# Routed-row dispatch: later send steps, a second outbox for the drain groups, and a shorter drain

A Trainium2 kernel in raw Bass, reviewed for correctness before it was run.

## The reference

~~~python
import numpy as np
import jax
import jax.numpy as jnp
def _softmax(x, axis=-1):
    return jax.nn.softmax(x, axis=axis)
def _gelu(x):
    return jax.nn.gelu(x, approximate=True)
def _silu(x):
    return jax.nn.silu(x)
def _sigmoid(x):
    return jax.nn.sigmoid(x)
def _layernorm(x, axis=-1, eps=1e-05):
    m = jnp.mean(x, axis=axis, keepdims=True)
    v = jnp.var(x, axis=axis, keepdims=True)
    return (x - m) / jnp.sqrt(v + eps)
def _scatter_add(tgt, idx, src, axis=0):
    return tgt.at[idx].add(src)
def _segment_sum(src, seg, n):
    return jax.ops.segment_sum(src, seg, n)
kernel_name = 'mk_flamingo_gated_d1_seqx_r8_e5e71d'
def setup_inputs(seed: int=0):
    np.random.seed(seed)
    _w = jnp.asarray
    def _rec_inputs():
        import jax
        import jax.numpy as jnp
        _rk = jax.random.key(seed)
        x = 2.818e-05 + 1 * jax.random.normal(jax.random.fold_in(_rk, 1), (32, 128, 128), jnp.float32)
        _lenS = 128 - jax.random.randint(jax.random.fold_in(_rk, 7), (32,), 0, max(1, 128 // 4) + 1, jnp.int32)
        _lenS2 = 128 - jax.random.randint(jax.random.fold_in(_rk, 8), (32,), 0, max(1, 128 // 4) + 1, jnp.int32)
        _ctx_2048P = jax.random.normal(jax.random.fold_in(_rk, 11), (32, 16, 256), jnp.float32)
        _ctx_2048c = jax.random.dirichlet(jax.random.fold_in(_rk, 511), 0.3 * jnp.ones((16,), jnp.float32), (32, 128))
        _ctx_2048t = jnp.einsum('bsk,bkd->bsd', _ctx_2048c, _ctx_2048P)
        _ctx_2048t = _ctx_2048t * jax.lax.rsqrt(jnp.mean(jnp.square(_ctx_2048t)) + 1e-12) * 0.953939
        ctx_2048 = -0.000125008 + 0.999885 * (_ctx_2048t + 0.3 * jax.random.normal(jax.random.fold_in(_rk, 611), (32, 128, 256), jnp.float32))
        _validS = jnp.arange(128)[None, :] < _lenS[:, None]
        _validS2 = jnp.arange(128)[None, :] < _lenS2[:, None]
        _causal = jnp.tril(jnp.ones((128, 128), dtype=bool))
        mask_BxS2_fk1 = jnp.where(jnp.broadcast_to(_validS2[:, :], (32, 128)), 1.0, 0.0).astype(jnp.float32)
        _g = jax.random.normal(jax.random.fold_in(_rk, 9001), (2, 1), jnp.float32)
        _g = jnp.sign(_g) * jnp.maximum(jnp.abs(_g), 1.0) + (_g == 0) * 1.0
        g_xattn = _g[0]
        g_ffn = _g[1]
        return (x, ctx_2048, mask_BxS2_fk1, g_xattn, g_ffn)
    x, ctx_2048, mask_BxS2_fk1, g_xattn, g_ffn = _rec_inputs()
    def _L0_xattn_setup():
        import jax, jax.numpy as jnp
        import numpy as np
        B, S, T = (32, 64, 64)
        SRC_SIZE, TGT_SIZE, OUT_SIZE, NUM_HEAD = (256, 128, 128, 8)
        HEAD_DIM = OUT_SIZE // NUM_HEAD
        key = jax.random.key(seed)
        ks = jax.random.split(key, 12)
        src = jax.random.normal(ks[0], (B, S, SRC_SIZE), dtype=jnp.float32)
        tgt = jax.random.normal(ks[1], (B, T, TGT_SIZE), dtype=jnp.float32)
        src_mask = (jax.random.uniform(ks[2], (B, S)) > 0.3).astype(jnp.float32)
        src_mask = src_mask.at[:, 0].set(1.0)
        tgt_mask = (jax.random.uniform(ks[3], (B, T)) > 0.3).astype(jnp.float32)
        tgt_mask = tgt_mask.at[:, 0].set(1.0)
        def lin(k, out_f, in_f):
            return jax.random.normal(k, (out_f, in_f), dtype=jnp.float32) / np.sqrt(in_f)
        W_src = lin(ks[4], 2 * OUT_SIZE, SRC_SIZE)
        b_src = jnp.zeros((2 * OUT_SIZE,), jnp.float32)
        W_tgt = lin(ks[5], OUT_SIZE, TGT_SIZE)
        b_tgt = jnp.zeros((OUT_SIZE,), jnp.float32)
        W_out = lin(ks[6], OUT_SIZE, OUT_SIZE + TGT_SIZE)
        b_out = jnp.zeros((OUT_SIZE,), jnp.float32)
        return {'src': src, 'tgt': tgt, 'src_mask': src_mask, 'tgt_mask': tgt_mask, 'W_src': W_src, 'b_src': b_src, 'W_tgt': W_tgt, 'b_tgt': b_tgt, 'W_out': W_out, 'b_out': b_out}
    _L0_xattn_all = _L0_xattn_setup()
    _L0_xattn_in = {k: v for k, v in _L0_xattn_all.items() if k in ('W_src', 'b_src', 'W_tgt', 'b_tgt', 'W_out', 'b_out')}
    del _L0_xattn_all
    def _L0_ffn_setup():
        import jax, jax.numpy as jnp
        import numpy as np
        B, S, D, H, E = (2, 256, 128, 512, 8)
        key = jax.random.key(seed)
        k0, k1, k2, k3 = jax.random.split(key, 4)
        x = jax.random.normal(k0, (B, S, D), dtype=jnp.float32)
        router_w = jax.random.normal(k1, (E, D), dtype=jnp.float32) * 0.02
        w1 = jax.random.normal(k2, (E, D, H), dtype=jnp.float32) * 0.02
        w2 = jax.random.normal(k3, (E, H, D), dtype=jnp.float32) * 0.02
        return {'x': x, 'router_w': router_w, 'w1': w1, 'w2': w2}
    _L0_ffn_all = _L0_ffn_setup()
    _L0_ffn_in = {k: v for k, v in _L0_ffn_all.items() if k in ('router_w', 'w1', 'w2')}
    del _L0_ffn_all
    return {'x': x, 'ctx_2048': ctx_2048, 'mask_BxS2_fk1': mask_BxS2_fk1, 'g_xattn': g_xattn, 'g_ffn': g_ffn, 'L0_xattn_W_src': _L0_xattn_in['W_src'], 'L0_xattn_b_src': _L0_xattn_in['b_src'], 'L0_xattn_W_tgt': _L0_xattn_in['W_tgt'], 'L0_xattn_b_tgt': _L0_xattn_in['b_tgt'], 'L0_xattn_W_out': _L0_xattn_in['W_out'], 'L0_xattn_b_out': _L0_xattn_in['b_out'], 'L0_ffn_router_w': _L0_ffn_in['router_w'], 'L0_ffn_w1': _L0_ffn_in['w1'], 'L0_ffn_w2': _L0_ffn_in['w2']}
def reference(x, ctx_2048, mask_BxS2_fk1, g_xattn, g_ffn, L0_xattn_W_src, L0_xattn_b_src, L0_xattn_W_tgt, L0_xattn_b_tgt, L0_xattn_W_out, L0_xattn_b_out, L0_ffn_router_w, L0_ffn_w1, L0_ffn_w2):
    import jax
    import jax.numpy as jnp
    def _L0_xattn_ref(src, tgt, src_mask, tgt_mask, W_src, b_src, W_tgt, b_tgt, W_out, b_out):
        import jax, jax.numpy as jnp
        import numpy as np
        B, S, T = (32, 64, 64)
        SRC_SIZE, TGT_SIZE, OUT_SIZE, NUM_HEAD = (256, 128, 128, 8)
        HEAD_DIM = OUT_SIZE // NUM_HEAD
        b, s, _ = src.shape
        t = tgt.shape[1]
        src_trans = jnp.einsum('bsf,of->bso', src, W_src) + b_src
        tgt_trans = jnp.einsum('btf,of->bto', tgt, W_tgt) + b_tgt
        src_trans = src_trans * src_mask[:, :, None]
        tgt_trans = tgt_trans * tgt_mask[:, :, None]
        src_key, src_val = jnp.split(src_trans, 2, axis=2)
        k = src_key.reshape(b, s, NUM_HEAD, HEAD_DIM)
        v = src_val.reshape(b, s, NUM_HEAD, HEAD_DIM)
        q = tgt_trans.reshape(b, t, NUM_HEAD, HEAD_DIM)
        scores = jnp.einsum('bthd,bshd->bhts', q, k) / np.sqrt(HEAD_DIM)
        scores = jnp.where(src_mask[:, None, None, :] == 0, -jnp.inf, scores)
        attn = jax.nn.softmax(scores, axis=-1)
        tgt_update = jnp.einsum('bhts,bshd->bthd', attn, v).reshape(b, t, OUT_SIZE)
        cat_tgt = jnp.concatenate([tgt, tgt_update], axis=2)
        return jnp.einsum('btf,of->bto', cat_tgt, W_out) + b_out
    def _L0_ffn_ref(x, router_w, w1, w2):
        import jax, jax.numpy as jnp
        import numpy as np
        B, S, D, H, E = (2, 256, 128, 512, 8)
        b, s, d = x.shape
        e = router_w.shape[0]
        xf = x.reshape(-1, d)
        probs = jax.nn.softmax(xf @ router_w.T, axis=-1)
        topv, topi = jax.lax.top_k(probs, 2)
        topv = topv / (topv.sum(axis=-1, keepdims=True) + 1e-09)
        cw = (jax.nn.one_hot(topi, e, dtype=xf.dtype) * topv[..., None]).sum(axis=1)
        h = jax.nn.gelu(jnp.einsum('td,edh->teh', xf, w1), approximate=False)
        y = jnp.einsum('teh,ehd->ted', h, w2)
        out = jnp.einsum('te,ted->td', cw, y)
        return out.reshape(b, s, d)
    x = x + jnp.tanh(g_xattn[0]) * _L0_xattn_ref(ctx_2048, _layernorm(x, axis=-1), mask_BxS2_fk1, mask_BxS2_fk1, L0_xattn_W_src, L0_xattn_b_src, L0_xattn_W_tgt, L0_xattn_b_tgt, L0_xattn_W_out, L0_xattn_b_out)
    x = x + jnp.tanh(g_ffn[0]) * _L0_ffn_ref(_layernorm(x, axis=-1), L0_ffn_router_w, L0_ffn_w1, L0_ffn_w2)
    return x
_drawn_inputs = setup_inputs
def setup_inputs(seed=0):
    import zlib
    import numpy as np
    out = dict(_drawn_inputs(seed))
    spreads = {'L0_xattn_b_src': (0.0, 0.1), 'L0_xattn_b_tgt': (0.0, 0.769), 'L0_xattn_b_out': (0.0, 0.1)}
    factors = {}
    for name, (base, spread) in spreads.items():
        noise = np.random.default_rng([zlib.crc32(name.encode()), seed]).standard_normal(out[name].shape)
        drawn = base * np.exp(spread * noise) if base else spread * noise
        out[name] = jnp.asarray(drawn.astype(out[name].dtype))
    for name, factor in factors.items():
        out[name] = (out[name] * factor).astype(out[name].dtype)
    return out
~~~

## The kernel before

This version passed the check below.

Parts that the change does not touch are left out, as marked.

~~~python
from contextlib import ExitStack
import concourse.bass as bass
from concourse import mybir
F32 = mybir.dt.float32
BF16 = mybir.dt.bfloat16
U32 = mybir.dt.uint32
I32 = mybir.dt.int32
F32R = mybir.dt.float32r
ALU = mybir.AluOpType
ACT = mybir.ActivationFunctionType
AX = mybir.AxisListType
BATCH = 32
T = 128
D = 128
SRC = 256
FCH = SRC // 128
HEADS = 8
HD = D // HEADS
HALF = HEADS // 2
VPAD = 32
EXPERTS = 8
HID = 512
HCH = HID // 128
GROUP = 4
GROUPS = BATCH // GROUP
EPS = 1e-5
SCALE = float(HD) ** -0.5
MASKED = 1e30
LAG_PROJ = 4
LAG_SCORE = 6
LAG_PV = 7
LAG_O = 8
LAG_OUT = 3
LAG_ROUTE = 4
LAG_SEND = 5
STEADY = LAG_SEND
DRAINED = GROUPS + LAG_SEND + 1
ROW = D + 2
CAP = BATCH * T
REGION = CAP + 128
PICKS = 2 * BATCH * T
RING = 8
XRING = 4
LAG_UP = 2
LAG_HT = 3
LAG_DOWN = 4
SLOTS = -(-(PICKS // 128 + EXPERTS - 1) // RING) * RING
SPARE = SLOTS - PICKS // 128
NOWHERE = 1 << 20
W1_STEPS = range(GROUP, GROUP + EXPERTS)
def each_step(eng, body):
    for g in range(STEADY):
        for k in range(GROUP):
            body(g, k)
    with eng.Fori(STEADY, GROUPS) as g:
        for k in range(GROUP):
            body(g, k)
    for g in range(GROUPS, DRAINED):
        for k in range(GROUP):
            body(g, k)
def sequence(g, k, lag):
    n = GROUP * g + (k - lag)
    if isinstance(n, int) and not 0 <= n < BATCH:
        return None
    return n
def group(g, lag):
    n = g - lag
    if isinstance(n, int) and not 0 <= n < GROUPS:
        return None
    return n
def each_slot(eng, body):
    for r in range(RING):
        body(0, r)
    with eng.Fori(1, SLOTS // RING) as q:
        for r in range(RING):
            body(q, r)
    for r in range(LAG_DOWN):
        body(SLOTS // RING, r)
def slot_of(q, r, lag):
    j = RING * q + (r - lag)
    if isinstance(j, int) and not 0 <= j < SLOTS:
        return None
    return j
def wait(eng, sem, value):
    if not isinstance(value, int) or value > 0:
        eng.wait_ge(sem, value)
def gated_cross_attention_moe(nc, x, ctxT, mask, weights, vectors, w1, w2, ident_c, tables_c,
                              integers_c, rows, picked, out):
    with ExitStack() as stack:
        def sb(name, shape, dt=F32):
            return stack.enter_context(nc.sbuf_tensor(name, shape, dt))
        def bank(name, cols=512):
            return stack.enter_context(nc.psum_tensor(name, [128, cols], F32))
        def sem(name):
            return stack.enter_context(nc.semaphore(name))
# ... lines 96 to 101 left out
        below = tables[:, HEADS + SLOTS + EXPERTS + 128:].rearrange("p (a b) -> p a b", a=EXPERTS)
        integers = sb("integers", [128, PICKS // 128 + 2], I32)
        dest = integers[:, 0:PICKS // 128].rearrange("p (b k) -> p b k", k=2)
        padmeta = integers[:, PICKS // 128:]
        strict_b = sb("strict_b", [128, 128], BF16)
        ones_b = sb("ones_b", [128, 128], BF16)
        padrow = sb("padrow", [128, ROW])
        regions = sb("regions", [128, EXPERTS])
        wts = sb("wts", [128, FCH * SRC + D + 2 * D + 128 + 2])
# ... lines 111 to 156 left out
        rs2 = sb("rs2", [128, GROUP])
        x2n = sb("x2n", [128, GROUP, D])
        x2nT = sb("x2nT", [128, GROUP, T])
        lmax = sb("lmax", [128, GROUP])
        lcen = sb("lcen", [128, GROUP, EXPERTS])
        lexp = sb("lexp", [128, GROUP, EXPERTS])
        lsum = sb("lsum", [128, GROUP])
        linv = sb("linv", [128, GROUP])
        rprob = sb("rprob", [128, GROUP, EXPERTS])
        top = sb("top", [128, GROUP, 8])
        topi = sb("topi", [128, GROUP, 8], U32)
        topf = sb("topf", [128, GROUP, 8])
        tsum = sb("tsum", [128, GROUP])
        tinv = sb("tinv", [128, GROUP])
        tw = sb("tw", [128, GROUP])
        sel = sb("sel", [128, 2, GROUP, EXPERTS])
        sel_b = sb("sel_b", [128, GROUP, EXPERTS], BF16)
        before = sb("before", [128, EXPERTS], BF16)
        picks = sb("picks", [128, EXPERTS])
        place = sb("place", [128, GROUP, EXPERTS])
        placed = sb("placed", [128, 2, GROUP, EXPERTS])
        pos = sb("pos", [128, 2, GROUP])
        posi = sb("posi", [128, 2, GROUP], I32)
        xr = sb("xr", [128, 2, GROUP, ROW])
        total = sb("total", [128, EXPERTS])
        more = sb("more", [128, EXPERTS, BATCH])
        nslots = sb("nslots", [128, EXPERTS])
        upto = sb("upto", [128, EXPERTS, EXPERTS])
        ends = sb("ends", [128, EXPERTS])
        past = sb("past", [128, SLOTS, EXPERTS])
        gone = sb("gone", [128, SLOTS, EXPERTS])
        sexp = sb("sexp", [128, SLOTS])
        sgone = sb("sgone", [128, SLOTS])
        srow = sb("srow", [128, SLOTS])
        slot_row = sb("slot_row", [128, SLOTS], I32)
        slot_exp = sb("slot_exp", [128, SLOTS], I32)
        prow = sb("prow", [128, EXPERTS])
        pad_row = sb("pad_row", [128, EXPERTS], I32)
        w1h = sb("w1h", [128, EXPERTS, HID], F32R)
        w1l = sb("w1l", [128, EXPERTS, HID], F32R)
        xg = sb("xg", [128, RING, ROW])
        xh = sb("xh", [128, XRING, 128], F32R)
        xl = sb("xl", [128, XRING, 128], F32R)
# ... lines 200 to 251 left out
        s_on = sem("s_on")
        s_onTp = sem("s_onTp")
        s_onT = sem("s_onT")
        s_oproj = sem("s_oproj")
        s_x2 = sem("s_x2")
        s_st2 = sem("s_st2")
        s_nm2 = sem("s_nm2")
        s_ln2 = sem("s_ln2")
        s_rs2 = sem("s_rs2")
        s_x2n = sem("s_x2n")
        s_x2Tp = sem("s_x2Tp")
        s_x2nT = sem("s_x2nT")
        s_xr = sem("s_xr")
        s_lg = sem("s_lg")
        s_rt = sem("s_rt")
        s_lexp = sem("s_lexp")
        s_rank = sem("s_rank")
        s_pos = sem("s_pos")
        s_send = sem("s_send")
        s_pads = sem("s_pads")
        s_total = sem("s_total")
        s_plan = sem("s_plan")
        s_w1h = sem("s_w1h")
        s_w1l = sem("s_w1l")
        f_load = [sem(f"f_load{i}") for i in range(RING)]
        f_xT = sem("f_xT")
        f_xh = sem("f_xh")
        f_xl = sem("f_xl")
        f_up = sem("f_up")
        f_gelu = sem("f_gelu")
        f_hT = sem("f_hT")
        f_hTs = sem("f_hTs")
        f_down = sem("f_down")
        f_y = sem("f_y")
        f_send = [sem(f"f_send{i}") for i in range(RING)]
        f_settled = sem("f_settled")
        s_yb = [sem(f"s_yb{i}") for i in range(2)]
# ... lines 289 to 291 left out
        ROUTE = 23
        STATS = 2 * GROUP
        POS = 5
        SEND = 16 * 2 * GROUP
        PLAN = 16
        PAD_ROWS = 3
# ... lines 298 to 301 left out
        GT = GROUP * T
        def flat(ap):
            return ap.rearrange("p a b -> p (a b)")
        def heads(ap):
            return ap.rearrange("p (h s) -> p h s", h=HALF)
        def seqs(ap):
            return ap.rearrange("p (b s) -> p b s", b=GROUP)
        block = stack.enter_context(nc.Block())
        @block.sync
        def _(sp):
            def row_of(at, highest):
                return nc.values_load(
                    at, engines=[mybir.EngineType.SP], min_val=0, max_val=highest,
                    skip_runtime_bounds_check_because="no expert has more than CAP rows, and no "
                    "slot past an expert's last one starts behind SPARE slots of zeros")
            sp.dma_start(xs[:, 0:GROUP, :], x_v[:, 0:GROUP, :]).then_inc(s_x, 16)
# ... lines 318 to 330 left out
            sp.dma_start(w1s[:, :, :], w1.rearrange("e d h -> d e h")).then_inc(s_ffnw, 16)
            with sp.Fori(1, GROUPS) as g:
                sp.wait_ge(s_x, 16 * g)
                sp.dma_start(xs[:, bass.ds(GROUP * g, GROUP), :],
                             x_v[:, bass.ds(GROUP * g, GROUP), :]).then_inc(s_x, 16)
                for b in range(GROUP):
                    sp.wait_ge(s_proj, GROUP * g + (b - GROUP + 1))
                    sp.dma_start(ctxs[:, b, :, :],
                                 ctxT[:, bass.ds(GROUP * g + b, 1), :, :]
                                 .rearrange("p o c t -> p (o c) t")).then_inc(s_ctx[b], 16)
            for e in range(EXPERTS):
                sp.dma_start(w2s[:, e, :, :], w2[e, :, :].rearrange("(c p) d -> p c d", p=128)
                             ).then_inc(s_ffnw, 16)
            sp.wait_ge(s_pad0, 2)
            sp.dma_start(rows[EXPERTS * REGION:EXPERTS * REGION + 128 * SPARE, :]
                         .rearrange("(i p) c -> p i c", p=128),
                         padrow[:, :].unsqueeze(1).broadcast_to([128, SPARE, ROW])).then_inc(s_pads, 16)
            sp.wait_ge(s_plan, PAD_ROWS)
            for e in range(EXPERTS):
                r = row_of(pad_row[0:1, e:e + 1], EXPERTS * REGION - 128)
                sp.dma_start(rows[bass.ds(r, 128), :], padrow[:, :]).then_inc(s_pads, 16)
            sp.wait_ge(s_plan, PLAN)
            sp.wait_ge(s_pads, 16 * (1 + EXPERTS))
            sp.wait_ge(s_send, SEND * GROUPS)
            def load(j, r, first):
                at = row_of(slot_row[0:1, j:j + 1] if isinstance(j, int)
                            else slot_row[0:1, bass.ds(j, 1)], (EXPERTS + 1) * REGION - 128)
                if not first:
                    sp.wait_ge(f_send[r], 2 * (j - r))
                sp.dma_start(xg[:, r, :], rows[bass.ds(at, 128), :]).then_inc(f_load[r], 16)
            for r in range(RING):
                load(r, r, True)
            with sp.Fori(1, SLOTS // RING) as q:
                for r in range(RING):
                    load(RING * q + r, r, False)
            for r in range(RING):
                sp.wait_ge(f_send[r], 16 * (SLOTS // RING))
            for j in range(2):
                sp.dma_start(yb[:, j, :, :, :], picked_v[:, GROUP * j:GROUP * (j + 1), :, :]
                             ).then_inc(s_yb[j], 16)
            with sp.Fori(1, GROUPS // 2) as q:
                for j in range(2):
                    G = 2 * q + j
                    sp.wait_ge(s_y2, G - 1)
                    sp.dma_start(yb[:, j, :, :, :], picked_v[:, bass.ds(GROUP * G, GROUP), :, :]
                                 ).then_inc(s_yb[j], 16)
            sp.wait_ge(s_out, 16 * GROUPS)
        @block.gpsimd
        def _(pool):
# ... lines 380 to 386 left out
            def step(g, k):
                G = group(g, 0)
                if k == 1 and G is not None:
                    pool.wait_ge(s_ln1, G + 1)
                    wait(pool, s_xn, GROUP * G)
                    nc.gpsimd.tensor_tensor(rs1[:, :], ve1[:, :], minus_half[:, :],
                                            ALU.pow).then_inc(s_rs1, 1)
                if isinstance(g, int) and (g, k) == (0, 2):
                    pool.wait_ge(s_tables, 32)
                    nc.gpsimd.tensor_scalar(penalty[0:1, :], maskrow[:, :], -1.0, MASKED,
                                            ALU.add, ALU.mult).then_inc(s_pen, 1)
                G = group(g, LAG_OUT)
                if k == 2 and G is not None:
                    pool.wait_ge(s_ln2, G + 1)
                    wait(pool, s_x2n, GROUP * G)
                    nc.gpsimd.tensor_tensor(rs2[:, :], ve2[:, :], minus_half[:, :],
                                            ALU.pow).then_inc(s_rs2, 1)
                G = group(g, LAG_SEND)
                if k in (0, 1) and G is not None:
                    pool.wait_ge(s_pos, POS * G + 4)
                    pool.wait_ge(s_rt, ROUTE * G + ROUTE)
                    pool.wait_ge(s_xr, 2 * G + 2)
                    settled()
                    for b in range(GROUP):
                        nc.gpsimd.indirect_dma_start(
                            out=rows, out_offset=bass.IndirectOffsetOnAxis(ap=posi[:, k, b:b + 1], axis=0),
                            in_=xr[:, k, b, :], in_offset=None).then_inc(s_send, 16)
                n = sequence(g, k, LAG_PROJ)
                if n is not None:
                    r = (k - LAG_PROJ) % 2
                    pool.wait_ge(s_k, n + 1)
                    wait(pool, s_sc, 2 * (n - 1))
                    nc.gpsimd.tensor_tensor(
                        kblk[:, r, :, :], kT[:, r, :].unsqueeze(1).broadcast_to([128, HEADS, T]),
                        headmask.unsqueeze(2).broadcast_to([128, HEADS, T]),
                        ALU.mult).then_inc(s_kb, 1)
                G = group(g, 0)
                if k == 3 and G is not None:
                    if isinstance(g, int) and g == 0:
                        pool.wait_ge(s_setup, 2)
                    pool.wait_ge(s_xn, GROUP * G + GROUP)
                    nc.gpsimd.tensor_tensor(
                        xs[:, bass.ds(GROUP * G, GROUP), :], xs[:, bass.ds(GROUP * G, GROUP), :],
                        bout_g[:, :].unsqueeze(1).broadcast_to([128, GROUP, D]),
                        ALU.add).then_inc(s_xb, 1)
            bound = pool.to_reg(PICKS - 1)
            carriers = []
            def settled():
                carriers.append(None)
                c = len(carriers) % 32
                return nc.gpsimd.tensor_tensor(pscratch[0:1, c:c + 1], minus_half[0:1, 0:1],
                                               minus_half[0:1, 0:1], ALU.add)
            each_step(pool, step)
            def send(j, r):
                pool.wait_ge(f_y, j + 1)
                wait(pool, f_settled, j)
                settled().then_inc(f_settled, 1)
                nc.gpsimd.indirect_dma_start(
                    out=picked, out_offset=bass.IndirectOffsetOnAxis(
                        ap=xg[:, r, D + 1:D + 2].bitcast(I32), axis=0),
                    in_=yo[:, r, :], in_offset=None, bounds_check=bound,
                    oob_is_err=False).then_inc(f_send[r], 16)
            for r in range(RING):
                send(r, r)
            with pool.Fori(1, SLOTS // RING) as q:
                for r in range(RING):
                    send(RING * q + r, r)
        @block.scalar
        def _(act):
            act.wait_ge(s_wts, 32)
            nc.scalar.activation(tgates[:, :], gates[:, :], ACT.Tanh).then_inc(s_gate, 1)
            def step(g, k):
                G = group(g, LAG_ROUTE)
                if k == 2 and G is not None:
                    wait(act, s_send, SEND * G)
                    for i in range(2):
                        nc.scalar.activation(xr[:, i, :, 0:D], x2n[:, :, :], ACT.Copy).then_inc(s_xr, 1)
                n = sequence(g, k, LAG_PROJ)
                if n is not None:
                    act.wait_ge(s_xT, n + 1)
                    wait(act, s_proj, n - 1)
                    nc.scalar.activation(xnT[:, (k - LAG_PROJ) % 2, :], ps_xT[:, 0:T],
                                         ACT.Copy).then_inc(s_xnT, 1)
                G = group(g, LAG_OUT)
                if k == 0 and G is not None:
                    act.wait_ge(s_onTp, G + 1)
                    wait(act, s_oproj, G)
                    nc.scalar.activation(flat(onT[:, :, :]), ps_tail[:, :], ACT.Copy).then_inc(s_onT, 1)
                if k == 3 and G is not None:
                    act.wait_ge(s_x2Tp, G + 1)
                    wait(act, s_lg, G)
                    nc.scalar.activation(flat(x2nT[:, :, :]), ps_tail[:, :],
                                         ACT.Copy).then_inc(s_x2nT, 1)
                n = sequence(g, k, LAG_PV)
                if n is not None:
                    r = (k - LAG_PV) % 2
                    wait(act, s_pv, n - 1)
                    for h in range(2):
                        act.wait_ge(s_pT, 2 * n + (h + 1))
                        nc.scalar.activation(flat(probT[:, r, HALF * h:HALF * (h + 1), :]),
                                             ps_pT[h][:, :], ACT.Copy).then_inc(s_pTs, 1)
                n = sequence(g, k, LAG_SCORE)
                if n is not None:
                    r = (k - LAG_SCORE) % 2
                    for h in range(2):
                        act.wait_ge(s_cen, 2 * n + (h + 1))
                        p = flat(prob[:, r, HALF * h:HALF * (h + 1), :])
                        nc.scalar.activation(p, p, ACT.Exp, scale=SCALE).then_inc(s_exp, 1)
                G = group(g, LAG_ROUTE)
                if k == 2 and G is not None:
                    act.wait_ge(s_rt, ROUTE * G + 2)
                    nc.scalar.activation(flat(lexp[:, :, :]), flat(lcen[:, :, :]),
                                         ACT.Exp).then_inc(s_lexp, 1)
                if isinstance(g, int) and GROUP * g + k in W1_STEPS:
                    e = GROUP * g + k - W1_STEPS[0]
                    act.wait_ge(s_ffnw, 16)
                    nc.scalar.activation(w1h[:, e, :], w1s[:, e, :], ACT.Copy).then_inc(s_w1h, 1)
                n = sequence(g, k, LAG_PV)
                if n is not None:
                    act.wait_ge(s_pv, n + 1)
                    wait(act, s_o, n)
                    nc.scalar.activation(flat(oT[:, :, :]), ps_o[:, 0:2 * T], ACT.Copy).then_inc(s_oT, 1)
            each_step(act, step)
            def work(q, r):
                j = slot_of(q, r, 0)
                if j is not None:
                    act.wait_ge(f_xT, j + 1)
                    wait(act, f_up, j - XRING + 1)
                    nc.scalar.activation(xh[:, r % XRING, :], ps_x[r % 2][:, 0:128],
                                         ACT.Copy).then_inc(f_xh, 1)
                j = slot_of(q, r, LAG_UP)
                if j is not None:
                    i = (r - LAG_UP) % 2
                    act.wait_ge(f_up, j + 1)
                    wait(act, f_hT, j - 1)
                    nc.scalar.activation(hid[:, i, :, :], heads(ps_score[i][:, :]),
                                         ACT.Gelu).then_inc(f_gelu, 1)
            each_slot(act, work)
            for G in range(GROUPS):
                act.wait_ge(s_y2, G + 1)
                act.dma_start(out_v[:, GROUP * G:GROUP * (G + 1), :],
                              xs[:, GROUP * G:GROUP * (G + 1), :]).then_inc(s_out, 16)
        @block.vector
        def _(dve):
            carriers = []
            def settled():
                carriers.append(None)
                c = len(carriers) % 32
                nc.vector.memset(scratch[:, c:c + 1], 0.0)
            def statistics(G, s, st, mv, ve, nm, done, used):
                wait(dve, used, GROUP * G)
                settled()
                for b in range(GROUP):
                    nc.vector.bn_stats(st[:, b, :], xs[:, bass.ds(GROUP * G + b, 1), :]
                                       .rearrange("p o d -> p (o d)")).then_inc(s, 1)
                dve.wait_ge(s, STATS * G + GROUP)
# ... lines 543 to 554 left out
            def late_setup():
# ... lines 556 to 560 left out
                dve.wait_ge(s_ints, 16)
                nc.vector.tensor_copy(padrow[:, D:ROW].bitcast(I32), padmeta).then_inc(s_pad0, 1)
                nc.vector.tensor_copy(strict_b[:, :], strict).then_inc(s_late, 1)
                nc.vector.tensor_scalar(regions[:, :], iota8, float(REGION), None, ALU.mult).then_inc(s_late, 1)
                dve.wait_ge(s_late, 5)
                settled()
            def normalise(G, seqs_of, dst, nm, rs, done):
                for b in seqs_of:
                    nc.vector.tensor_scalar(
                        dst[:, b, :], xs[:, bass.ds(GROUP * G + b, 1), :].rearrange("p o d -> p (o d)"),
                        nm[:, b:b + 1], rs[:, b:b + 1], ALU.add, ALU.mult).then_inc(done, 1)
            def route(G):
# ... lines 573 to 578 left out
                logits = seqs(ps_tail[:, :])[:, :, 0:EXPERTS]
                def per_expert(ap):
                    return ap.unsqueeze(2).broadcast_to([128, GROUP, EXPERTS])
                dve.wait_ge(s_lg, G + 1)
                then(nc.vector.tensor_reduce(lmax[:, :], logits, AX.X, ALU.max))
# ... lines 584 to 595 left out
                for b in range(GROUP):
                    then(nc.vector.max(top[:, b, :], rprob[:, b, :]))
                done()
                settled()
                for b in range(GROUP):
                    then(nc.vector.max_index(topi[:, b, :], top[:, b, :], rprob[:, b, :]))
                done()
                then(nc.vector.tensor_copy(topf[:, :, :], topi[:, :, :]))
                then(nc.vector.scalar_tensor_tensor(tsum[:, :], top[:, :, 0], 1e-9, top[:, :, 1],
                                                    ALU.add, ALU.add))
                done()
                experts = iota8.unsqueeze(1).broadcast_to([128, GROUP, EXPERTS])
                wait(dve, s_pos, POS * G)
                for i in range(2):
                    then(nc.vector.tensor_tensor(sel[:, i, :, :], experts, per_expert(topf[:, :, i]),
                                                 ALU.is_equal))
                then(nc.vector.reciprocal(tinv[:, :], tsum[:, :]))
                done()
                then(nc.vector.tensor_tensor(sel_b[:, :, :], sel[:, 0, :, :], sel[:, 1, :, :], ALU.add))
                then(nc.vector.tensor_scalar(tw[:, :], tinv[:, :], tgates[:, 1:2], None, ALU.mult))
                done()
                then(nc.vector.tensor_reduce(picks[:, :], sel_b[:, :, :].rearrange("p b e -> p e b"),
                                             AX.X, ALU.add))
                wait(dve, s_send, SEND * G)
                then(nc.vector.tensor_tensor(
                    xr[:, :, :, D].rearrange("p k b -> p b k"), top[:, :, 0:2],
                    tw[:, :].unsqueeze(2).broadcast_to([128, GROUP, 2]), ALU.mult))
                then(nc.vector.tensor_copy(
                    xr[:, :, :, D + 1].bitcast(I32),
                    dest[:, bass.ds(GROUP * G, GROUP), :].rearrange("p b k -> p k b")))
                done()
                assert at[0] == ROUTE
            def position(G):
                dve.wait_ge(s_rank, G + 1)
                wait(dve, s_send, SEND * G)
                nc.vector.tensor_tensor(
                    place[:, :, :], ps_tail[:, 0:GROUP * EXPERTS].rearrange("p (b e) -> p b e", b=GROUP),
                    regions[:, :].unsqueeze(1).broadcast_to([128, GROUP, EXPERTS]),
                    ALU.add).then_inc(s_pos, 1)
                dve.wait_ge(s_pos, POS * G + 1)
                nc.vector.tensor_tensor(
                    placed[:, :, :, :], sel[:, :, :, :],
                    place[:, :, :].unsqueeze(1).broadcast_to([128, 2, GROUP, EXPERTS]),
                    ALU.mult).then_inc(s_pos, 1)
                dve.wait_ge(s_pos, POS * G + 2)
                nc.vector.tensor_reduce(pos[:, :, :], placed[:, :, :, :], AX.X, ALU.add).then_inc(s_pos, 1)
                dve.wait_ge(s_pos, POS * G + 3)
                nc.vector.tensor_copy(posi[:, :, :], pos[:, :, :]).then_inc(s_pos, 1)
                nc.vector.tensor_tensor(before[:, :], before[:, :], picks[:, :], ALU.add).then_inc(s_pos, 1)
                dve.wait_ge(s_pos, POS * G + POS)
            def plan():
                at = [0]
                def then(ins):
                    at[0] += 1
                    ins.then_inc(s_plan, 1)
                    dve.wait_ge(s_plan, at[0])
                dve.wait_ge(s_total, 1)
                then(nc.vector.tensor_copy(total[:, :], ps_tail[:, 0:EXPERTS]))
                then(nc.vector.tensor_tensor(prow[:, :], total[:, :], regions[:, :], ALU.add))
                then(nc.vector.tensor_copy(pad_row[:, :], prow[:, :]))
                then(nc.vector.tensor_scalar(srow[:, 0:BATCH], iota[:, 0:BATCH], 128.0, None, ALU.mult))
                then(nc.vector.tensor_tensor(
                    more[:, :, :], total[:, :].unsqueeze(2).broadcast_to([128, EXPERTS, BATCH]),
                    srow[:, 0:BATCH].unsqueeze(1).broadcast_to([128, EXPERTS, BATCH]), ALU.is_gt))
                then(nc.vector.tensor_reduce(nslots[:, :], more[:, :, :], AX.X, ALU.add))
                then(nc.vector.tensor_tensor(
# ... lines 662 to 679 left out
            def step(g, k):
                G = group(g, LAG_SEND)
                if k == 0 and G is not None:
                    position(G)
                G = group(g, LAG_OUT)
                if k == 2 and G is not None:
                    dve.wait_ge(s_rs2, G + 1)
                    dve.wait_ge(s_nm2, G + 1)
                    wait(dve, s_x2Tp, G)
                    wait(dve, s_xr, 2 * G)
                    normalise(G, range(GROUP), x2n, nm2, rs2, s_x2n)
                G = group(g, 0)
                if k == 2 and G is not None:
# ... lines 693 to 726 left out
                if n is not None:
                    r = (k - LAG_PROJ) % 2
                    cols = bass.ds(n * T, T)
                    if isinstance(n, int) and n in (0, GROUP):
                        dve.wait_ge(s_mask0 if n == 0 else s_mask, 16)
                    dve.wait_ge(s_proj, n + 1)
                    wait(dve, s_kb, n - 1)
# ... lines 734 to 743 left out
                    dve.wait_ge(s_xb, g)
                    x1 = xs[:, bass.ds(n, 1), :].rearrange("p o d -> p (o d)")
                    nc.vector.tensor_tensor(x1, ps_proj[:, 3 * T:4 * T], x1, ALU.add).then_inc(s_xo, 1)
                G = group(g, 0)
# ... lines 748 to 750 left out
                G = group(g, LAG_OUT)
                if k == 1 and G is not None:
                    dve.wait_ge(s_oproj, G + 1)
                    wait(dve, s_xo, GROUP * G + GROUP)
                    x4 = xs[:, bass.ds(GROUP * G, GROUP), :]
                    nc.vector.tensor_tensor(x4, seqs(ps_tail[:, :]), x4, ALU.add).then_inc(s_x2, 1)
                    dve.wait_ge(s_x2, G + 1)
                    statistics(G, s_st2, st2, mv2, ve2, nm2, (s_nm2, s_ln2), s_x2n)
                G = group(g, LAG_ROUTE)
                if k == 2 and G is not None:
                    route(G)
                G = group(g, 0)
                if k == 3 and G is not None:
                    wait(dve, s_xT, GROUP * G)
                    normalise(G, range(2, GROUP), xn, nm1, rs1, s_xn)
                if isinstance(g, int) and (g, k) == (0, 1):
                    early_setup()
                if isinstance(g, int) and (g, k) == (1, 0):
                    late_setup()
                if isinstance(g, int) and GROUP * g + k in W1_STEPS:
                    e = GROUP * g + k - W1_STEPS[0]
                    dve.wait_ge(s_w1h, e + 1)
# ... lines 773 to 798 left out
            def add_picks(q):
                for j in range(2):
                    G = 2 * q + j
                    x4 = xs[:, bass.ds(GROUP * G, GROUP), :]
                    dve.wait_ge(s_yb[j], 16 * (q + 1))
                    nc.vector.tensor_tensor(x4, x4, yb[:, j, :, 0, :], ALU.add).then_inc(s_y1, 1)
                    dve.wait_ge(s_y1, G + 1)
                    nc.vector.tensor_tensor(x4, x4, yb[:, j, :, 1, :], ALU.add).then_inc(s_y2, 1)
            with dve.Fori(0, GROUPS // 2) as q:
                add_picks(q)
        @block.tensor
        def _(pe):
            pe.wait_ge(s_ident, 16)
            def step(g, k):
# ... lines 813 to 818 left out
                G = group(g, LAG_OUT)
# ... lines 820 to 825 left out
                if k == 3 and G is not None:
                    pe.wait_ge(s_x2n, GROUP * G + GROUP)
                    wait(pe, s_rt, ROUTE * (G - 1) + 2)
                    for b in range(GROUP):
                        last = nc.tensor.transpose(ps_tail[:, b * T:(b + 1) * T], x2n[:, b, :], ident[:, :])
                    last.then_inc(s_x2Tp, 1)
                G = group(g, LAG_ROUTE)
                if k == 2 and G is not None:
                    pe.wait_ge(s_x2nT, G + 1)
                    wait(pe, s_x2, min(G + 2, GROUPS) if isinstance(G, int) else G + 2)
                    wait(pe, s_pos, POS * (G - 1) + 1)
                    for b in range(GROUP):
                        last = nc.tensor.matmul(ps_tail[:, b * 128:(b + 1) * 128], x2nT[:, b, :],
# ... lines 839 to 841 left out
                if n is not None:
                    r = (k - LAG_SCORE) % 2
                    if isinstance(n, int) and n == 0:
                        pe.wait_ge(s_pen, 1)
                    pe.wait_ge(s_q, n + 1)
                    pe.wait_ge(s_kb, n + 1)
                    for h in range(2):
# ... lines 849 to 852 left out
                        nc.tensor.matmul(ps_score[h][:, :], onesrow[:, :],
                                         penalty[:, bass.ds(n * T, T)].unsqueeze(1)
                                         .broadcast_to([128, HALF, T]),
                                         start=False, stop=True).then_inc(s_sc, 1)
                G = group(g, LAG_OUT)
                if k == 0 and G is not None:
                    pe.wait_ge(s_on, GROUP * G + GROUP)
                    wait(pe, s_x2nT, G)
                    wait(pe, s_pos, POS * (G - 2) + 1)
                    for b in range(GROUP):
                        last = nc.tensor.transpose(ps_tail[:, b * T:(b + 1) * T], on[:, b, :], ident[:, :])
# ... lines 864 to 881 left out
                if n is not None:
# ... lines 883 to 886 left out
                    wait(pe, s_xo, n)
                    if isinstance(n, int) and n == 0:
                        pe.wait_ge(s_setup, 1)
                    for c in range(FCH):
# ... lines 891 to 910 left out
                G = group(g, LAG_ROUTE)
                if k == 3 and G is not None:
                    pe.wait_ge(s_rt, ROUTE * G + 21)
                    if isinstance(G, int) and G == 0:
                        pe.wait_ge(s_late, 5)
                    pe.wait_ge(s_x2nT, min(G + 2, GROUPS) if isinstance(G, int) else G + 2)
                    nc.tensor.matmul(ps_tail[:, 0:GROUP * EXPERTS], strict_b[:, :], flat(sel_b[:, :, :]),
                                     start=True, stop=False)
# ... lines 919 to 927 left out
            each_step(pe, step)
            pe.wait_ge(s_pos, POS * GROUPS)
            nc.tensor.matmul(ps_tail[:, 0:EXPERTS], ones_b[:, :], before[:, :], start=True,
                             stop=True).then_inc(s_total, 1)
# ... lines 932 to 934 left out
            def experts_of(first, count):
                at = (slot_exp[0:1, first:first + count] if isinstance(first, int)
                      else slot_exp[0:1, bass.ds(first, count)])
                _, values = nc.values_load_multi_w_load_instructions(
                    at, engines=[mybir.EngineType.PE], min_val=0, max_val=EXPERTS - 1,
                    skip_runtime_bounds_check_because="the plan takes the minimum with the last expert")
                return [bass.ds(v, 1) for v in values]
            turn = {}
            def work(q, r):
                if r == 0:
                    first = RING * q - LAG_DOWN if not isinstance(q, int) or q > 0 else 0
                    last = SLOTS if isinstance(q, int) and q == SLOTS // RING else RING * q + RING - LAG_UP
                    count = RING - LAG_UP + LAG_DOWN if not isinstance(q, int) else last - first
# ... lines 948 to 988 left out
def kernel(x, ctx_2048, mask_BxS2_fk1, g_xattn, g_ffn, L0_xattn_W_src, L0_xattn_b_src,
# ... lines 990 to 1001 left out
    arrays = {
# ... lines 1003 to 1010 left out
        "tables_c": np.concatenate([
            np.kron(np.eye(HEADS), np.ones((HD, 1))), np.tile(np.arange(SLOTS + EXPERTS), (128, 1)),
            np.triu(np.ones((128, 128)), 1),
            np.tile(np.tril(np.ones((EXPERTS, EXPERTS))).reshape(1, -1), (128, 1))],
            axis=1).astype(np.float32),
        "integers_c": np.concatenate([dest, np.tile(np.array([0, NOWHERE], np.int32), (128, 1))], axis=1),
# ... lines 1017 to 1019 left out
    args = {k: nc.dram_tensor(k, a.shape, mybir.dt.from_np(a.dtype), kind="ExternalInput").ap()
            for k, a in arrays.items()}
    out = nc.dram_tensor("out", [BATCH, T, D], F32, kind="ExternalOutput").ap()
    rows = nc.dram_tensor("rows", [(EXPERTS + 1) * REGION, ROW], F32, kind="Internal").ap()
    picked = nc.dram_tensor("picked", [PICKS, D], F32, kind="Internal").ap()
# ... lines 1025 to 1028 left out
~~~

## The change

The change moves the indirect scatter of routed rows on the Pool queue from steps 0 and 1 of a group to steps 2 and 3, so that Pool no longer stalls early in the group on the positions computed there. `xr` and `posi` get a second buffer with its own send semaphore. `outbox(G)` alternates the two buffers over the last groups, so that routing one group can overlap sending the one before. The groups handled up to and just after the runtime loop stay on buffer 0, and the drain is one group shorter because its last trip had no work.

~~~diff
--- before.py
+++ after.py
@@ -33,9 +33,9 @@
 LAG_OUT = 3
 LAG_ROUTE = 4
 LAG_SEND = 5
 STEADY = LAG_SEND
-DRAINED = GROUPS + LAG_SEND + 1
+DRAINED = GROUPS + LAG_SEND
 ROW = D + 2
 CAP = BATCH * T
 REGION = CAP + 128
 PICKS = 2 * BATCH * T
@@ -67,8 +67,14 @@
     n = g - lag
     if isinstance(n, int) and not 0 <= n < GROUPS:
         return None
     return n
+def outbox(G):
+    shared = GROUPS - LAG_ROUTE
+    if not isinstance(G, int) or G <= shared:
+        return 0, G
+    i = (G - shared) % 2
+    return i, (G - shared - i) // 2 + (shared if i == 0 else 0)
 def each_slot(eng, body):
     for r in range(RING):
         body(0, r)
     with eng.Fori(1, SLOTS // RING) as q:
@@ -175,10 +181,10 @@
         picks = sb("picks", [128, EXPERTS])
         place = sb("place", [128, GROUP, EXPERTS])
         placed = sb("placed", [128, 2, GROUP, EXPERTS])
         pos = sb("pos", [128, 2, GROUP])
-        posi = sb("posi", [128, 2, GROUP], I32)
-        xr = sb("xr", [128, 2, GROUP, ROW])
+        posi = sb("posi", [128, 2, 2, GROUP], I32)
+        xr = sb("xr", [128, 2, 2, GROUP, ROW])
         total = sb("total", [128, EXPERTS])
         more = sb("more", [128, EXPERTS, BATCH])
         nslots = sb("nslots", [128, EXPERTS])
         upto = sb("upto", [128, EXPERTS, EXPERTS])
@@ -266,9 +272,9 @@
         s_rt = sem("s_rt")
         s_lexp = sem("s_lexp")
         s_rank = sem("s_rank")
         s_pos = sem("s_pos")
-        s_send = sem("s_send")
+        s_send = [sem(f"s_send{i}") for i in range(2)]
         s_pads = sem("s_pads")
         s_total = sem("s_total")
         s_plan = sem("s_plan")
         s_w1h = sem("s_w1h")
@@ -350,9 +356,10 @@
                 r = row_of(pad_row[0:1, e:e + 1], EXPERTS * REGION - 128)
                 sp.dma_start(rows[bass.ds(r, 128), :], padrow[:, :]).then_inc(s_pads, 16)
             sp.wait_ge(s_plan, PLAN)
             sp.wait_ge(s_pads, 16 * (1 + EXPERTS))
-            sp.wait_ge(s_send, SEND * GROUPS)
+            for i, used in (outbox(GROUPS - 2), outbox(GROUPS - 1)):
+                sp.wait_ge(s_send[i], SEND * (used + 1))
             def load(j, r, first):
                 at = row_of(slot_row[0:1, j:j + 1] if isinstance(j, int)
                             else slot_row[0:1, bass.ds(j, 1)], (EXPERTS + 1) * REGION - 128)
                 if not first:
@@ -401,17 +408,19 @@
                     wait(pool, s_x2n, GROUP * G)
                     nc.gpsimd.tensor_tensor(rs2[:, :], ve2[:, :], minus_half[:, :],
                                             ALU.pow).then_inc(s_rs2, 1)
                 G = group(g, LAG_SEND)
-                if k in (0, 1) and G is not None:
+                if k in (2, 3) and G is not None:
+                    i = outbox(G)[0]
                     pool.wait_ge(s_pos, POS * G + 4)
                     pool.wait_ge(s_rt, ROUTE * G + ROUTE)
                     pool.wait_ge(s_xr, 2 * G + 2)
                     settled()
                     for b in range(GROUP):
                         nc.gpsimd.indirect_dma_start(
-                            out=rows, out_offset=bass.IndirectOffsetOnAxis(ap=posi[:, k, b:b + 1], axis=0),
-                            in_=xr[:, k, b, :], in_offset=None).then_inc(s_send, 16)
+                            out=rows, out_offset=bass.IndirectOffsetOnAxis(
+                                ap=posi[:, i, k - 2, b:b + 1], axis=0),
+                            in_=xr[:, i, k - 2, b, :], in_offset=None).then_inc(s_send[i], 16)
                 n = sequence(g, k, LAG_PROJ)
                 if n is not None:
                     r = (k - LAG_PROJ) % 2
                     pool.wait_ge(s_k, n + 1)
@@ -457,11 +466,13 @@
             nc.scalar.activation(tgates[:, :], gates[:, :], ACT.Tanh).then_inc(s_gate, 1)
             def step(g, k):
                 G = group(g, LAG_ROUTE)
                 if k == 2 and G is not None:
-                    wait(act, s_send, SEND * G)
+                    box, used = outbox(G)
+                    wait(act, s_send[box], SEND * used)
                     for i in range(2):
-                        nc.scalar.activation(xr[:, i, :, 0:D], x2n[:, :, :], ACT.Copy).then_inc(s_xr, 1)
+                        nc.scalar.activation(xr[:, box, i, :, 0:D], x2n[:, :, :],
+                                             ACT.Copy).then_inc(s_xr, 1)
                 n = sequence(g, k, LAG_PROJ)
                 if n is not None:
                     act.wait_ge(s_xT, n + 1)
                     wait(act, s_proj, n - 1)
@@ -615,20 +626,22 @@
                 then(nc.vector.tensor_scalar(tw[:, :], tinv[:, :], tgates[:, 1:2], None, ALU.mult))
                 done()
                 then(nc.vector.tensor_reduce(picks[:, :], sel_b[:, :, :].rearrange("p b e -> p e b"),
                                              AX.X, ALU.add))
-                wait(dve, s_send, SEND * G)
+                box, used = outbox(G)
+                wait(dve, s_send[box], SEND * used)
                 then(nc.vector.tensor_tensor(
-                    xr[:, :, :, D].rearrange("p k b -> p b k"), top[:, :, 0:2],
+                    xr[:, box, :, :, D].rearrange("p k b -> p b k"), top[:, :, 0:2],
                     tw[:, :].unsqueeze(2).broadcast_to([128, GROUP, 2]), ALU.mult))
                 then(nc.vector.tensor_copy(
-                    xr[:, :, :, D + 1].bitcast(I32),
+                    xr[:, box, :, :, D + 1].bitcast(I32),
                     dest[:, bass.ds(GROUP * G, GROUP), :].rearrange("p b k -> p k b")))
                 done()
                 assert at[0] == ROUTE
             def position(G):
                 dve.wait_ge(s_rank, G + 1)
-                wait(dve, s_send, SEND * G)
+                box, used = outbox(G)
+                wait(dve, s_send[box], SEND * used)
                 nc.vector.tensor_tensor(
                     place[:, :, :], ps_tail[:, 0:GROUP * EXPERTS].rearrange("p (b e) -> p b e", b=GROUP),
                     regions[:, :].unsqueeze(1).broadcast_to([128, GROUP, EXPERTS]),
                     ALU.add).then_inc(s_pos, 1)
@@ -639,9 +652,9 @@
                     ALU.mult).then_inc(s_pos, 1)
                 dve.wait_ge(s_pos, POS * G + 2)
                 nc.vector.tensor_reduce(pos[:, :, :], placed[:, :, :, :], AX.X, ALU.add).then_inc(s_pos, 1)
                 dve.wait_ge(s_pos, POS * G + 3)
-                nc.vector.tensor_copy(posi[:, :, :], pos[:, :, :]).then_inc(s_pos, 1)
+                nc.vector.tensor_copy(posi[:, box, :, :], pos[:, :, :]).then_inc(s_pos, 1)
                 nc.vector.tensor_tensor(before[:, :], before[:, :], picks[:, :], ALU.add).then_inc(s_pos, 1)
                 dve.wait_ge(s_pos, POS * G + POS)
             def plan():
                 at = [0]
~~~

## The check

The check is the build for the chip, then a run in the instruction-level simulator with its race detector on. The run must end, and the outputs must be finite and agree with the reference within bounds. The ways it can end:

A. it passes
B. a data race: two accesses to the same memory (SBUF, PSUM or DRAM) that nothing orders, a PSUM bank conflict among them
C. a semaphore race: a wait that different increments can meet, or an increment or clear that is not ordered with a wait and can change what the wait sees
D. deadlock or hang: instructions wait on each other for ever, whether the build finds the cycle, the simulator stops, or the run times out
E. NaN or inf turns up in an output or on the way
F. wrong values: finite, but they differ from the reference by more than the check allows
G. a read of memory that was never written or still holds another tile's data, or an access out of bounds
H. the build refuses the kernel: no space, an operand or instruction that the hardware rules do not allow, or a check of the builder such as low-precision accumulation
I. the chip stops the program with an error

## The review, before the run

**Outbox arithmetic.** With GROUPS = 8 and LAG_ROUTE = 4, `shared` is 4.
- Groups 0 to 4 give (0, G), group 5 gives (1, 0), group 6 gives (0, 5) and group 7 gives (1, 1).
- Runtime values of G are 1..3 in route and 0..2 in send, so the non-int branch `return 0, G` is correct for them.
- SEND = 16·2·4 = 128. Box 0 ends at 6·128 = 768 and box 1 at 256, which match SP's `SEND * (used + 1)` waits. Safe.

**Drain length.** Group 7 is positioned and sent at g = 12, and `range(8, 13)` includes 12. The longest sequence lag, 8, ends at g = 9. Safe.

**Buffers, shapes, dtypes.**
- Writers of `xr` and `posi` wait on the semaphore of the box they overwrite, and the sends read that same box.
- `xr[:, box, :, :, D]` has the shape it had before. The two larger tensors add about 4 KiB per partition, and there is one more semaphore. The hidden allocations leave a small doubt about space.
- `place`, `placed` and `pos` are still used by Vector alone, ordered by `s_pos`.
- Arithmetic is unchanged.

**Order of the engines around the send. This place deserves the least trust.** In the loop only box 0 is used, so routing group G still needs every send of group G−1. Those sends now sit at steps (g, 2) and (g, 3) of the same g.

Take the first loop trip, g = 5.

1. Scalar at (5, 2) has G = 1. Its first action is `wait(act, s_send[box], SEND * used)`, which means `s_send[0] >= 128`. That is all eight scatters of group 0, both picks.
2. Pool issues pick 0 of group 0 at (5, 2). That brings the semaphore to 4·16 = 64 only. Pick 1 is issued at (5, 3).
3. Between the two, Pool's program has the `kblk` multiply of step (5, 2). Its n is 4·5 + 2 − 4 = 18, and it is guarded by `pool.wait_ge(s_k, n + 1)`, so `s_k >= 19`.
4. Key 18 comes from Vector, behind `dve.wait_ge(s_proj, n + 1)`, so projection 18 must have finished on the tensor engine.
5. Projection 18 needs `xnT` of sequence 18. The projection's own wait is in a left-out line. However, Scalar reuses an `xnT` slot on `wait(act, s_proj, n - 1)`, so `s_proj` counts only after `xnT` has been read.
6. Scalar writes `xnT` of 18 under `n = sequence(g, k, LAG_PROJ)` at (5, 2). In program order this comes after the wait in item 1.

The cycle is Scalar (`s_send[0]` at 64 of 128) → Pool (`s_k`) → Vector (`s_proj`) → tensor engine (`s_xnT`) → Scalar. Each engine runs its stream in order, so none of them can step past.

The old placement had no such cycle. Both picks left at (g, 0) and (g, 1), before the `kblk` of (g, 1). That needed only `xnT` up to step (g, 0), which Scalar had issued before its wait at (g, 2).

The second box does not help here. It first serves group 5, routed at g = 9, when n ≥ 32 and no `kblk` work remains. Every trip with both a `kblk` step and a send wait (g = 5 to 8) uses box 0 with `used = G`.

**Vector.** `route` also waits for these sends at (g, 2), but the projection work of that step comes before it. Vector alone would not close a cycle. Pool's `rs2` also precedes the sends.

**What could show first.** g = 4 routes group 0 with a wait value of 0, which `wait` skips, so nothing before (5, 2) is held up by a wait for the sends. No new race or unwritten read is reached ahead of the stall.

Chances: A 3%, B 1%, C 1%, D 92%, E 0.5%, F 0.5%, G 0.5%, H 1%, I 0.5%.
Forecast: D.

## The result

The version deadlocked.

~~~text
DeadlockException: Deadlock detected!
simulate(): machine quiescent with 11 timeline(s) still parked — deadlock:
  core 0 I-1222: parked on SemWait { wait: SyncWait { sync_type: semaphore, id: 161, ant_name: Some("s_send0"), wait_mode: sem_ge_reg, wait_value: None, wait_reg: Some("Activation_tmp_1219") }, receive_overhead_ns: 8 }
  core 0 I-1223: parked on DeviceAcquire { device: Engine { engine: Activation, component: WAIT_STAGE }, role: OTHER, parts: DeviceParts { mask: 65535, mode: 0 } }
  core 0 I-1225: parked on DeviceAcquire { device: Engine { engine: Activation, component: WAIT_STAGE }, role: OTHER, parts: DeviceParts { mask: 65535, mode: 0 } }
  core 0 I-2379: parked on SemWait { wait: SyncWait { sync_type: semaphore, id: 155, ant_name: Some("s_xr"), wait_mode: sem_ge_reg, wait_value: None, wait_reg: Some("DVE_tmp_2376") }, receive_overhead_ns: 7 }
  core 0 I-2380: parked on DeviceAcquire { device: Engine { engine: DVE, component: WAIT_STAGE }, role: OTHER, parts: DeviceParts { mask: 65535, mode: 0 } }
  core 0 I-2381: parked on DeviceAcquire { device: Engine { engine: DVE, component: WAIT_STAGE }, role: OTHER, parts: DeviceParts { mask: 65535, mode: 0 } }
  core 0 I-2382: parked on DeviceAcquire { device: Engine { engine: DVE, component: WAIT_STAGE }, role: OTHER, parts: DeviceParts { mask: 65535, mode: 0 } }
  core 0 I-2384: parked on DeviceAcquire { device: Engine { engine: DVE, component: WAIT_STAGE }, role: OTHER, parts: DeviceParts { mask: 65535, mode: 0 } }
  core 0 I-4138: parked on SemWait { wait: SyncWait { sync_type: semaphore, id: 126, ant_name: Some("s_xnT"), wait_mode: sem_ge_reg, wait_value: None, wait_reg: Some("PE_tmp_4087") }, receive_overhead_ns: 12 }
  core 0 I-5513: parked on SemWait { wait: SyncWait { sync_type: semaphore, id: 127, ant_name: Some("s_proj"), wait_mode: sem_ge_reg, wait_value: None, wait_reg: Some("SP_tmp_105") }, receive_overhead_ns: 0 }
  core 0 I-599: parked on SemWait { wait: SyncWait { sync_type: semaphore, id: 128, ant_name: Some("s_k"), wait_mode: sem_ge_reg, wait_value: None, wait_reg: Some("Pool_tmp_595") }, receive_overhead_ns: 8 }
  Core 0: ACT waits for PL, PL waits for DVE, DVE waits for ACT.
  The program has branches, so an instruction said to be still to come may never run.
  Core 0: ACT is stuck at I-1222 (Activation, kernel.py:473): s_send0 (Sem161) is 64 and must be >= 128. PL I-585 (DMACopy, kernel.py:419) adds 16 on each pass of its loop, and PL is stuck in that loop at I-599; 31 more instructions would add to it.
[cut]
~~~

## The repair

A later version passed the same check. Against the failing version:

~~~diff
--- before.py
+++ after.py
@@ -403,29 +403,30 @@
                     nc.gpsimd.tensor_scalar(penalty[0:1, :], maskrow[:, :], -1.0, MASKED,
                                             ALU.add, ALU.mult).then_inc(s_pen, 1)
                 G = group(g, LAG_OUT)
                 if k == 2 and G is not None:
                     pool.wait_ge(s_ln2, G + 1)
                     wait(pool, s_x2n, GROUP * G)
                     nc.gpsimd.tensor_tensor(rs2[:, :], ve2[:, :], minus_half[:, :],
                                             ALU.pow).then_inc(s_rs2, 1)
                 G = group(g, LAG_SEND)
-                if k in (2, 3) and G is not None:
+                pick = k if not isinstance(G, int) or G < GROUPS - LAG_ROUTE else k - 2
+                if pick in (0, 1) and G is not None:
                     i = outbox(G)[0]
                     pool.wait_ge(s_pos, POS * G + 4)
                     pool.wait_ge(s_rt, ROUTE * G + ROUTE)
                     pool.wait_ge(s_xr, 2 * G + 2)
                     settled()
                     for b in range(GROUP):
                         nc.gpsimd.indirect_dma_start(
                             out=rows, out_offset=bass.IndirectOffsetOnAxis(
-                                ap=posi[:, i, k - 2, b:b + 1], axis=0),
-                            in_=xr[:, i, k - 2, b, :], in_offset=None).then_inc(s_send[i], 16)
+                                ap=posi[:, i, pick, b:b + 1], axis=0),
+                            in_=xr[:, i, pick, b, :], in_offset=None).then_inc(s_send[i], 16)
                 n = sequence(g, k, LAG_PROJ)
                 if n is not None:
                     r = (k - LAG_PROJ) % 2
                     pool.wait_ge(s_k, n + 1)
                     wait(pool, s_sc, 2 * (n - 1))
                     nc.gpsimd.tensor_tensor(
                         kblk[:, r, :, :], kT[:, r, :].unsqueeze(1).broadcast_to([128, HEADS, T]),
                         headmask.unsqueeze(2).broadcast_to([128, HEADS, T]),
                         ALU.mult).then_inc(s_kb, 1)
~~~

## Which parts matter

Each of these was run through the same check:

- only the part of the repair at lines 412 to 412 (from `if k in (2, 3) and G is not None:`) of the failing version: was refused by the build ("IndexError: index -2 for dimension 2 is out of range [0, 2) for [128, 2, 2, 4]. Note bass does not support negative indexing. /   line 385, in gated_cross_attention_moe: @block.gpsimd /   line 449, in _: each_step(pool, step)")

## Why

**The fault.** The change moved the scatters of a routed group on Pool by two steps, with `if k in (2, 3) and G is not None:`. The waits for those scatters in the routing of the next group stayed at step 2. In the runtime loop `outbox` returns `0, G`, so routing group G still has to wait for every scatter of group G−1, and these are now issued at steps 2 and 3 of the same g.

**The trip.** The message says `s_send0 (Sem161) is 64 and must be >= 128`. With SEND = 128 this means `used` = 1, so G = 1. With LAG_ROUTE = 4 that is g = 5, the first trip of the loop. The value 64 is four scatters of 16, which is pick 0 of group 0. In code order at g = 5:

1. Scalar, step 2, reaches `wait(act, s_send[box], SEND * used)`. After this wait stand its two `s_xr` increments for group 1 and its `xnT` copy for sequence 18.
2. Pool, step 2, issues pick 0, then comes to the `kblk` multiply with n = 4·5 + 2 − 4 = 18 and `pool.wait_ge(s_k, n + 1)`, that is 19. Pick 1 stands in step 3, after this wait. Pool is parked on `s_k`.
3. Vector, step 2, meets `wait(dve, s_xr, 2 * G)` in its LAG_OUT block with G = 2, so it needs 4. Group 0 gave 2, and the other 2 are Scalar's increments from item 1. The projection block that serves key 18 stands further down in Vector's step.

So Scalar waits for Pool's pick 1, Pool waits for Vector's key, and Vector waits for Scalar's copies. This is the ring the tool prints: `ACT waits for PL, PL waits for DVE, DVE waits for ACT.`

The tensor engine is parked on `s_xnT`. By Scalar's order that count is 18, because the copy for sequence 18 comes after the blocked wait. `dve.wait_ge(s_proj, n + 1)` ties key 18 to that projection, so the code also holds a second, longer ring through the tensor engine. SP, on `s_proj`, is held up downstream.

At g = 4 the same Scalar wait has the value 0 and is skipped. Before the change both picks left at steps 0 and 1, ahead of the step 2 wait.

**The repair.** `pick = k if not isinstance(G, int) or G < GROUPS - LAG_ROUTE else k - 2` puts groups 0 to 3 back at steps 0 and 1, and leaves groups 4 to 7 at steps 2 and 3.

- Groups 0 to 3 are sent at g = 5 to 8. In each of these trips a `kblk` step and a wait on the previous group's sends fall in the same trip. Group 3 belongs here: at (8, 2) n is 30, still below 32.
- From g = 9, n is at least 32, so no `kblk` work remains. The two boxes also separate the group being routed from the one being sent. Group 5 waits for no sends. Group 6 needs groups 0 to 4, all issued by (9, 3). Group 7 needs group 5, sent at g = 10.

This cures the fault, since it removes the ring rather than hiding it.

The two index lines with `pick` are required by the new steps. With the condition alone, k = 0 gives k − 2 = −2, and the build answered `IndexError: index -2 for dimension 2 is out of range [0, 2) for [128, 2, 2, 4]`, which is the shape of `posi`.

The second outbox, the two semaphores, SP's final waits and the shorter drain are in the passing version unchanged, so they are not the cause.

**Not settled.** The increments of `s_k` and the tensor engine's wait on `s_xnT` are in left-out lines; the tool's text supplies them. Whether the ring through the tensor engine would deadlock alone was not run.

## On a chip

Yes, the kernel would hang on a chip as well. The ring consists of ordinary semaphore waits in the streams of Scalar, Pool and Vector, and the Trainium skill's page "Debugging Trainium Hangs" names an unsatisfiable set of semaphore waits as a cause of kernel hangs. No run on a chip is shown.

## The review in hindsight

The forecast was right. The deciding step was to put numbers on the wait, `s_send[0] >= 128`, and to set it beside "That brings the semaphore to 4·16 = 64 only", with the `kblk` wait standing between the two picks. The tool printed those same two values.

There is one gap. The review closed Vector with "`route` also waits for these sends at (g, 2), but the projection work of that step comes before it. Vector alone would not close a cycle." That holds for `route`'s own wait on the sends, but apart from the `s_proj` wait of item 4 the review named no other wait of Vector in that step. The LAG_OUT block at `k == 2` holds `wait(dve, s_xr, 2 * G)` and stands before the projection block. With G = 2 it needs 4, and Scalar supplies the last two only after its blocked wait. Vector therefore also closes a shorter ring together with Scalar and Pool, and it is the ring the tool reports.

The review's ring through the tensor engine agrees with that engine being parked on `s_xnT`, but it is the longer one. Listing every printed wait in Vector's step 2 in code order, with its value at g = 5, would have shown the shorter ring.

## What to carry to other kernels

When an issue of work is moved to a later step of a software pipeline, find every wait on its semaphore. Check that the whole count a wait needs is issued, in the issuing engine's program order, before any wait there that depends on the waiter's later work. A second buffer relaxes this only in the trips that use it, so count which trips still run on one buffer. Indices computed from the step number must move together with the condition that selects the step.
